# A change to a kernel

A Trainium2 kernel in raw Bass. Each change is traced through the code before it is run; then its result is given, and at the end why.

## The inputs

From the reference program:

~~~python
kernel_name = 'mk_cond_resid_d4_seqx_r4_d2e8c6'
~~~

The reference program's inputs, by name, type and shape:

~~~text
x: float32 [64, 64, 1024]
itok_B_0_15: int32 [64]
itok_B_0_2: int32 [64]
itok_B_0_7: int32 [64]
L0_cond_weights: float32 [16, 64, 64]
L1_cond_W: float32 [1024, 1024]
L1_cond_lora_A: float32 [5, 1024, 32]
L1_cond_lora_B_w: float32 [1024, 32]
L2_cond_weight: float32 [16, 1024, 1024]
L3_cond_W: float32 [1024, 1024]
L3_cond_Wr: float32 [8, 1024]
L3_cond_A: float32 [8, 16, 1024]
L3_cond_B: float32 [8, 1024, 16]
~~~

## The kernel

This version passes the check below. Parts that the changes do not touch are left out, as marked.

~~~python
from contextlib import ExitStack
import concourse.bass as bass
from concourse import mybir
ALU = mybir.AluOpType
ACT = mybir.ActivationFunctionType
F32 = mybir.dt.float32
F32R = mybir.dt.float32r
F16 = mybir.dt.float16
BF16 = mybir.dt.bfloat16
I32 = mybir.dt.int32
U32 = mybir.dt.uint32
X = mybir.AxisListType.X
ABSMAX = bass.bass_isa.ReduceOp.absmax
P = 128
EXPONENT = 0x7F800000
HI, LO = 0, 1
PASSES = [(HI, HI), (HI, LO), (LO, HI)]
TOP = 14
MEAN = 10
XTOP = TOP - MEAN
SCALE_MAX = 2.0 ** 60
WCHUNK = 2048
def cond_stack_kernel(nc, x, ids, W0, W1, A1, B1, W2, W3, A3, B3, shape_consts, out):
    B, C, D = x.shape
    NT = B * C // P
    K = D // P
    R1 = B1.shape[0]
    NL = A1.shape[2] // R1
    N1 = A1.shape[2]
    NE = A3.shape[2] - P
    N3 = A3.shape[2]
    RE = P // NE
    NA = W2.shape[0]
    WN = K * D
    BANK = 512
    HALVES = D // BANK
    assert 2 * C == P and NT * 2 == B and B >= 4 * NA
    with ExitStack() as ctx:
        def sb(name, shape, dt):
            return ctx.enter_context(nc.sbuf_tensor(name, shape, dt))
        def ps(name, shape, dt):
            return ctx.enter_context(nc.psum_tensor(name, shape, dt))
        def sem(name):
            return ctx.enter_context(nc.semaphore(name))
        w1 = sb("w1", [P, 2, WN], F16)
        w3 = sb("w3", [P, 2, WN], F16)
        w2 = sb("w2", [P, 2 * 2 * WN], F16)
# ... lines 48 to 55 stand in the diff
        parts = sb("parts", [P, 2, D], F16)
        xT = [sb(f"x{n}T", [P, 2, K, P], F16) for n in (1, 2, 3)]
        identh = sb("identh", [P, P], F16)
        consts = sb("consts", [P, P + B + 1], F32)
        ident, iotar, iotac = consts[:, 0:P], consts[0:B, P:P + B], consts[0:B, P + B:P + B + 1]
        iotae = consts[:, P:P + NE]
        ones = sb("ones", [1, P], F32)
        rowmax = sb("rowmax", [P, 3], F32)
        expo = sb("expo", [P, 3], F32)
        flip = sb("flip", [P, 3], F32)
# ... lines 66 to 82 stand in the diff
        c1 = sb("c1", [P, 1], F32)
        c3 = sb("c3", [P, 1], F32)
# ... lines 85 to 92 stand in the diff
        topf = sb("topf", [P, 8], F32)
        nmax = sb("nmax", [P, 1], F32)
# ... lines 95 to 102 stand in the diff
            at, scratch_end[0] = scratch_end[0], scratch_end[0] + cols
            assert scratch_end[0] <= D
            return scratch[0:rows, at:at + cols].bitcast(dt)
# ... lines 106 to 111 left out
        before = in_parts(B, B)
# ... lines 113 to 137 left out
        a1raw = over_w3_f32[:, 0:K * N1]
        a3raw = over_w3_f32[:, WCHUNK:WCHUNK + K * N3]
        w1raw = w2[:, 2 * WN:4 * WN].bitcast(F32)
        b1raw = xT[1][0:3 * R1].rearrange("p a k n -> p (a k n)").bitcast(F32)
        b3raw = xT[2][:, :, :, :].rearrange("p a k n -> p (a k n)").bitcast(F32)
        psY = ps("psY", [P, D], F32)
        psZ = ps("psZ", [P, D], F32)
# ... lines 145 to 151 stand in the diff
        same_ready, counted, order_ready, ordered = (
            sem(n) for n in ("same_ready", "counted", "order_ready", "ordered"))
        batch_ready, onecol_ready = sem("batch_ready"), sem("onecol_ready")
        b1_loaded, b3_loaded = sem("b1_loaded"), sem("b3_loaded")
        a_loaded = [sem("a1_loaded"), sem("a3_loaded")]
# ... lines 157 to 166 left out
        wmax_ready = sem("wmax_ready")
        wall_ready = sem("wall_ready")
        wrow_done, wrowmax_ready, wcast_done = sem("wrow_done"), sem("wrowmax_ready"), sem("wcast_done")
        wscale_ready = sem("wscale_ready")
        tmax_ready, trow_done, trowmax_ready, tcast_done = (
            sem(n) for n in ("tmax_ready", "trow_done", "trowmax_ready", "tcast_done"))
# ... lines 173 to 179 stand in the diff
        wprep_chain = sem("wprep_chain")
        tile_whi = sem("tile_whi")
        tile_wlo = sem("tile_wlo")
# ... lines 183 to 186 left out
        scale_ready = [sem(f"scale{n}_ready") for n in (1, 2, 3)]
        lo_ready = [sem(f"lo{n}_ready") for n in (1, 2, 3)]
        hi_ready = [sem(f"hi{n}_ready") for n in (1, 2, 3)]
        xT_done = [sem(f"x{n}T_done") for n in (1, 2, 3)]
        xT_ready = [sem(f"x{n}T_ready") for n in (1, 2, 3)]
        low_masked, low_ready, lowT_copied = sem("low_masked"), sem("low_ready"), sem("lowT_copied")
        top_ready, exp_ready, hg_ready, hgT_copied = (
            sem(n) for n in ("top_ready", "exp_ready", "hg_ready", "hgT_copied"))
        out_ready = sem("out_ready")
        bound_ready = [sem(f"bound{n}_ready") for n in (1, 2, 3)]
        scale_chain = [sem(f"scale{n}_chain") for n in (1, 2, 3)]
# ... lines 198 to 203 left out
        NCHUNK = WN // WCHUNK
        AT_A1, AT_W1, AT_E, AT_A3, AT_W3 = range(5)
        BY_TENSOR = 5
        UNITS = NCHUNK
# ... lines 208 to 222 left out
        def xT_of(n, u):
            return xT[0] if n == 2 and is_last(u) else xT[n]
        def on_tensor(n, u):
            return isinstance(u, int) and (u == 0 or n == 0 and u == 1 or n == 2 and is_last(u))
        def unscale_of(n, u):
            column = 3 if n == 2 and is_last(u) else n
            return unscale[:, column:column + 1]
# ... lines 230 to 236 stand in the diff
            def load_x(u, batch_of):
                if not (isinstance(u, int) and u == 0):
                    sp.wait_ge(x_ready[0], u)
                for h in range(2):
                    b = batch_of(h)
                    rows = slice(h * C, h * C + C)
                    sp.dma_start(xin[rows, :], x[bass.ds(b, 1)].rearrange("b c d -> (b c) d")
                                 ).then_inc(x_loaded, 16)
            def load_w0(u, adapter_of):
                for h in range(2):
                    rows = slice(h * C, h * C + C)
# ... lines 248 to 252 left out
            def transpose_parts(n, u):
                sp.wait_ge(hi_ready[n], u + 1)
                sp.wait_ge(lo_ready[n], u + 1)
                sp.sem_inc(transpose_due, 1)
# ... lines 257 to 264 left out
            def load_w3():
                for c in range(NCHUNK):
                    cols = slice(c * WCHUNK, c * WCHUNK + WCHUNK)
                    sp.wait_ge(whi_ready, c + 1)
                    sp.wait_ge(wlo_ready, c + 1)
                    sp.dma_start(w1raw[:, cols], W3[:, cols]).then_inc(w1_loaded[c], 16)
            def store(u):
                sp.wait_ge(out_ready, u + 1)
                for h in range(2):
                    b = sp.value_load(batch[0:1, bass.ds(2 * u + h, 1)], min_val=0, max_val=B - 1)
                    sp.dma_start(out[bass.ds(b, 1)].rearrange("b c d -> (b c) d"), x3_of(u)[h * C:h * C + C, :]
                                 ).then_inc(stored, 16)
            for n in range(3):
# ... lines 278 to 284 stand in the diff
            load_w1(0)
            load_w1(1)
            sp.wait_ge(batch_ready, 2)
# ... lines 288 to 301 stand in the diff
            store(0)
            with sp.Fori(2, NT - 1) as t:
                tile_loads(t + 1)
# ... lines 305 to 311 left out
            store(NT - 1)
            sp.wait_ge(stored, 32 * NT)
        @block.gpsimd
# ... lines 315 to 324 stand in the diff
                second, prior, _ = new_adapter(pool, t, 1)
                with pool.If(second > 0):
                    over_partitions(at_adapter(prior))
        @block.scalar
        def _(act):
            def high_parts(chunks, src, dst, n, scale_ap, done):
                for c in chunks:
                    at, m = c * WCHUNK, min(n, c * WCHUNK + WCHUNK)
                    nc.scalar.activation(dst(at, m), src[:, at:m], ACT.Copy, scale=scale_ap).then_inc(done, 1)
            def bound_chunk(c, src, n, loaded, over, column, adds=1):
                at, m = c * WCHUNK, min(n, c * WCHUNK + WCHUNK)
                act.wait_ge(*loaded)
                nc.scalar.activation(over[:, 0:m - at], src[:, at:m], ACT.Abs, accum_out=partmax[:, column:column + 1]
                                     ).then_inc(partmax_ready, adds)
            def bound_adapter(prior, over, chunks):
                i = at_adapter(prior)
                for c in chunks:
                    if c == 0:
                        act.wait_ge(wscale_ready, i)
                    else:
                        act.wait_ge(partmax_ready, i * UNITS + c)
                    bound_chunk(c, raw, WN, raw_chunks(prior)[c], over, c)
                act.drain()
# ... lines 348 to 350 left out
            def high_adapter(prior, slot, chunks):
                act.wait_ge(wscale_ready, at_adapter(prior) + 1)
                high_chunks(slot, chunks)
            def high_first_adapter(chunks):
                act.wait_ge(wscale_ready, AT_E + 1)
# ... lines 356 to 362 left out
            def row_bound(n, u):
                act.wait_ge(x_ready[n], u + 1)
                over = xT_of(n, u)[:, HI].rearrange("p k n -> p (k n)").bitcast(BF16)
                nc.scalar.activation(over, (x1, x2, x3_of(u))[n], ACT.Abs, scale=2.0 ** -MEAN,
                                     accum_out=rowmax[:, n:n + 1]).then_inc(bound_ready[n], 1)
# ... lines 368 to 374 left out
            def copy_transposed(n, u):
                act.wait_ge(xT_done[n], 2 if is_last(u) else u + 1)
                nc.scalar.copy(xT_of(n, u)[:, HI], psT[:, HI])
                nc.scalar.copy(xT_of(n, u)[:, LO], psT[:, LO]).then_inc(xT_ready[n], 16)
            def copy_high_transposed(n, u):
                act.wait_ge(xT_done[n], u + 1)
                nc.scalar.copy(xT[n][:, HI], psT[:, HI]).then_inc(xT_ready[n], 8)
            def load_adapter(prior, a):
                for c in range(NCHUNK):
                    cols = slice(c * WCHUNK, c * WCHUNK + WCHUNK)
                    act.wait_ge(whi_ready, split_before(prior) - NCHUNK + c + 1)
                    act.wait_ge(wlo_ready, split_before(prior) - NCHUNK + c + 1)
                    act.dma_start(raw[:, cols], W2[bass.ds(a, 1)].rearrange("a p n -> (a p) n")[:, cols]
                                  ).then_inc(raw_loaded[c], 16)
            def adapter_id(u, which):
# ... lines 390 to 399 stand in the diff
            def second_adapter(u):
# ... lines 401 to 407 stand in the diff
                act.wait_ge(wscale_ready, AT_W1 + 1)
                high_parts(chunks, w1raw, lambda c, m: w1[:, HI, c:m], WN, wscale[:, W1_:W1_ + 1], whi_ready)
            def high_w3(chunks):
                act.wait_ge(wscale_ready, AT_W3 + 1)
                high_parts(chunks, w1raw, lambda c, m: w3[:, HI, c:m], WN, wscale[:, W3_:W3_ + 1], fixed_hi)
            def high_small(i, raw_i, dst, n, column):
                act.wait_ge(wscale_ready, i + 1)
# ... lines 415 to 422 stand in the diff
            bound_w1(2)
            bound_w1(3)
            high_part(0, 0)
# ... lines 426 to 431 stand in the diff
            high_part(1, 0)
            high_first_adapter([0])
            copy_high_transposed(1, 0)
            high_first_adapter([1, 2])
# ... lines 436 to 448 stand in the diff
            high_w3([1])
            copy_transposed(2, 0)
            high_w3([2])
            copy_lowT(1)
            high_w3([3])
            act.wait_ge(fixed_lo, SMALL_CHUNKS + NCHUNK)
# ... lines 455 to 498 left out
        def _(dve):
            def scale_from(maxima, e, f, chain, base):
                nc.vector.tensor_scalar(f.bitcast(I32), maxima.bitcast(I32), EXPONENT, EXPONENT,
                                        ALU.bitwise_and, ALU.bitwise_xor).then_inc(chain, 1)
                nc.vector.tensor_scalar(e.bitcast(I32), maxima.bitcast(I32), EXPONENT, None,
                                        ALU.bitwise_and).then_inc(chain, 1)
                dve.wait_ge(chain, base + 2)
            WLINKS = 4
# ... lines 507 to 534 stand in the diff
                    weight_scale_of(at_adapter(prior), psU[:, CAST_AT:CAST_AT + 1], slot + SLOT)
                    adapter_low(prior, slot, [0])
            def second_scale(prior, slot):
                weight_max(at_adapter(prior), 0)
                dve.wait_ge(wall_ready, prior)
                weight_scale_of(at_adapter(prior), wall[:, 0:1], slot + SLOT)
            def low_parts(i, src, hi, lo, n, scale_ap, hi_done, hi_base, lo_done, chunks):
                dve.wait_ge(wprep_chain, i * WLINKS + WLINKS)
                dve.wait_ge(wscale_ready, i + 1)
                for j in chunks:
                    c, m = j * WCHUNK, min(n, j * WCHUNK + WCHUNK)
                    dve.wait_ge(hi_done, hi_base + j + 1)
                    nc.vector.scalar_tensor_tensor(out=lo(c, m), in0=src[:, c:m], scalar=scale_ap, in1=hi(c, m),
                                                   op0=ALU.mult, op1=ALU.subtract).then_inc(lo_done, 1)
# ... lines 549 to 560 left out
            ROWLINKS, UNSCALELINKS = 2, 2
# ... lines 562 to 570 left out
            def row_scale(n, u):
                base = u * ROWLINKS
# ... lines 573 to 575 left out
                nc.vector.tensor_scalar(scale[:, n:n + 1], f, 2.0 ** (XTOP - 1), SCALE_MAX,
                                        ALU.mult, ALU.min).then_inc(scale_ready[n], 1)
# ... lines 578 to 580 left out
            def row_unscale(n, u):
                base = u * UNSCALELINKS
                if n == 1:
                    nc.vector.tensor_tensor(w2inv[:, 0:1], winvtop[:, SLOT:SLOT + 1], notslot[:, bass.ds(u, 1)],
                                            ALU.mult).then_inc(unscale_chain, 1)
                    dve.wait_ge(unscale_chain, base + 1)
                    nc.vector.scalar_tensor_tensor(out=w2inv[:, 1:2], in0=winvtop[:, SLOT + 1:SLOT + 2],
                                                   scalar=tok[:, 2, bass.ds(u, 1)], in1=w2inv[:, 0:1],
                                                   op0=ALU.mult, op1=ALU.add).then_inc(unscale_chain, 1)
                    dve.wait_ge(unscale_chain, base + 2)
                by = (winvtop[:, W1_:W1_ + 1], w2inv[:, 1:2], winvtop[:, W3_:W3_ + 1])[n]
                nc.vector.tensor_scalar(unscale_of(n, u), expo[:, n:n + 1], 2.0 ** XTOP / SCALE_MAX, by,
                                        ALU.max, ALU.mult).then_inc(unscale_ready[n], 1)
            def split_low(n, u):
                src = rows_of(n, u)
                if n != 1 and not (isinstance(u, int) and u == 0):
                    row_unscale(n, u)
                if n == 2:
                    nc.vector.tensor_scalar(inv3[:, :], expo[:, n:n + 1], 2.0 ** XTOP / SCALE_MAX,
                                            winvtop[:, A3_:A3_ + 1], ALU.max, ALU.mult).then_inc(inv3_ready, 1)
# ... lines 601 to 611 left out
            def add_x2(u):
                dve.wait_ge(l1_done, u + 1)
                dve.wait_ge(unscale_ready[0], u + 1)
                nc.vector.scalar_tensor_tensor(out=x2, in0=psY[:, :], scalar=unscale[:, 0:1], in1=x1,
                                               op0=ALU.mult, op1=ALU.add).then_inc(x_ready[1], 1)
# ... lines 617 to 619 left out
            def add_x3(u, first):
# ... lines 621 to 624 left out
                nc.vector.scalar_tensor_tensor(out=x3_of(u), in0=psZ[:, :], scalar=unscale[:, 1:2], in1=x2,
                                               op0=ALU.mult, op1=ALU.add).then_inc(x_ready[2], 1)
            def make_out(u):
                dve.wait_ge(l3_done, u + 1)
                dve.wait_ge(unscale_ready[2], u + 1)
                nc.vector.scalar_tensor_tensor(out=x3_of(u), in0=psY[:, :], scalar=unscale_of(2, u), in1=x3_of(u),
                                               op0=ALU.mult, op1=ALU.add).then_inc(out_ready, 1)
            def make_low(u):
                dve.wait_ge(la1_done, u + 1)
                nc.vector.scalar_tensor_tensor(
                    out=lowm[:, :, :], in0=psS[:, 0:N1].rearrange("p (l r) -> p r l", l=NL), scalar=c1[:, 0:1],
                    in1=lmask[:, bass.ds(u, 1), :].to_broadcast([P, R1, NL]),
                    op0=ALU.mult, op1=ALU.mult).then_inc(low_masked, 1)
                dve.wait_ge(low_masked, u + 1)
                nc.vector.tensor_reduce(low[:, :], lowm[:, :, :], X, ALU.add).then_inc(low_chain, 1)
                dve.wait_ge(low_chain, u * 2 + 1)
# ... lines 641 to 647 stand in the diff
                choose_experts(u)
                weigh_experts(u)
                gate_rows(u)
            def choose_experts(u):
                base = u * GLINKS
                nc.vector.tensor_scalar(lbias[:, :], iotae, tok[:, 1, bass.ds(u, 1)], 5.0, ALU.is_equal, ALU.mult
                                        ).then_inc(gate_chain, 1)
                dve.wait_ge(gate_chain, base + 1)
                dve.wait_ge(la3_done, u + 1)
                dve.wait_ge(inv3_ready, u + 1)
                nc.vector.scalar_tensor_tensor(out=logits[:, :], in0=psS[:, P:N3], scalar=inv3[:, 0:1],
                                               in1=lbias[:, :],
                                               op0=ALU.mult, op1=ALU.add).then_inc(gate_chain, 1)
                dve.drain()
                nc.vector.max(top8[:, :], logits[:, :]).then_inc(gate_chain, 1)
                dve.wait_ge(gate_chain, base + 3)
                nc.vector.tensor_scalar(nmax[:, :], top8[:, 0:1], -1.0, None, ALU.mult).then_inc(top_ready, 1)
                nc.vector.max_index(topi[:, :], top8[:, :], logits[:, :]).then_inc(gate_chain, 1)
                dve.wait_ge(gate_chain, base + 4)
                nc.vector.tensor_copy(topf[:, :], topi[:, :]).then_inc(gate_chain, 1)
            def weigh_experts(u):
                base = u * GLINKS
                dve.wait_ge(exp_ready, u + 1)
                nc.vector.tensor_scalar(g[:, 1:2], g[:, 0:1], 1.0, None, ALU.add).then_inc(gate_chain, 1)
                dve.wait_ge(gate_chain, base + 6)
                nc.vector.reciprocal(g[:, 2:3], g[:, 1:2]).then_inc(gate_chain, 1)
                dve.wait_ge(gate_chain, base + 7)
# ... lines 675 to 678 left out
                dve.wait_ge(gate_chain, base + 9)
                nc.vector.tensor_scalar(gates[:, 1, :], iotae, topf[:, 1:2], g[:, 3:4], ALU.is_equal, ALU.mult
                                        ).then_inc(gate_chain, 1)
                dve.wait_ge(gate_chain, base + 10)
                nc.vector.scalar_tensor_tensor(out=gates[:, 0, :], in0=gates[:, 0, :], scalar=c3[:, 0:1],
                                               in1=gates[:, 1, :], op0=ALU.mult, op1=ALU.add
                                               ).then_inc(gate_chain, 1)
            def gate_rows(u):
                dve.wait_ge(gate_chain, u * GLINKS + GLINKS)
                nc.vector.tensor_tensor(hg[:, :].rearrange("p (e r) -> p e r", e=NE),
                                        psS[:, 0:P].rearrange("p (e r) -> p e r", e=NE),
                                        gates[:, 0, :].unsqueeze(2).to_broadcast([P, NE, RE]),
                                        ALU.mult).then_inc(hg_chain, 1)
# ... lines 692 to 698 stand in the diff
                choose_experts(t - 1)
                row_scale(1, t)
# ... lines 701 to 720 left out
            def link(ins):
                ins.then_inc(route_chain, 1)
                links[0] += 1
                dve.wait_ge(route_chain, links[0])
# ... lines 725 to 755 left out
            nc.vector.tensor_scalar(diag[:, :], ident[0:B, 0:B], keycol[:, 0:1], None, ALU.mult).then_inc(order_ready, 1)
# ... lines 757 to 791 left out
            link(nc.vector.tensor_copy(tok[:, :, :], psU[:, 0:3 * NT].rearrange("p (n t) -> p n t", n=3)))
            nc.vector.tensor_scalar(notslot[:, :], tok[:, 2, :], -1.0, 1.0, ALU.mult, ALU.add)
            for n in range(NL):
                nc.vector.tensor_scalar(lmask[:, :, n], tok[:, 0, :], float(n), 0.5, ALU.is_equal, ALU.mult)
            link(nc.vector.memset(lbias[:, :], 0.0))
            def fixed_low(i, src, n, dst, col, hi_done, before, lo_done):
                low_parts(i, src, lambda c, m: dst[:, HI, c:m], lambda c, m: dst[:, LO, c:m], n,
                          wscale[:, col:col + 1], hi_done, before, lo_done, range(-(-n // WCHUNK)))
# ... lines 800 to 834 stand in the diff
            split_adapter(AT_E, 0, 0, [0, 1])
            split_scale(0, 1)
            split_adapter(AT_E, 0, 0, [2])
            split_low(0, 1)
# ... lines 839 to 849 stand in the diff
            split_low(2, 0)
            dve.wait_ge(wprep_chain, AT_W3 * WLINKS + WLINKS)
            row_unscale(2, 0)
            low_w3([1])
            make_low(1)
# ... lines 855 to 860 stand in the diff
            last = NT - 1
            x2_and_gates(last)
            row_unscale(1, last)
            add_x3(last, False)
            row_scale(2, last)
            split_low(2, last)
            make_out(last - 1)
# ... lines 868 to 870 left out
        def _(pe):
            def layer0(u, tiles_before):
# ... lines 873 to 878 left out
                for n in range(HALVES):
                    cols = slice(n * BANK, n * BANK + BANK)
                    last = nc.tensor.matmul(psZ[:, cols], w0[:, :], xin[:, cols], start=True, stop=True)
                last.then_inc(l0_done, 1)
            def copied_before(n, u):
                if not isinstance(u, int):
# ... lines 885 to 895 stand in the diff
                pe.wait_ge(lo_ready[n], u + 1)
                if (n, u) != (0, 0):
                    pe.wait_ge(*copied_before(n, u))
                for part in (HI, LO):
                    for k in range(K):
                        last = nc.tensor.transpose(psT[:, part, k, :], parts[:, part, k * P:k * P + P], identh[:, :])
                last.then_inc(xT_done[n], 1)
            def projection(xt, w, n, done):
                for k in range(K):
                    for i, (xp, wp) in enumerate(PASSES):
                        last = nc.tensor.matmul(psS[:, 0:n], xt[:, xp, k, :], w[:, wp, k * n:k * n + n],
                                                start=(k == 0 and i == 0), stop=(k == K - 1 and i == 2))
                last.then_inc(done, 1)
# ... lines 909 to 917 left out
            FIRST, SECOND = range(K // 2), range(K // 2, K)
            def low_rank(n, terms, done):
                for i, (lhsT, b) in enumerate(terms):
                    last = nc.tensor.matmul(psY[:, n * BANK:n * BANK + BANK], lhsT, b[:, n * BANK:n * BANK + BANK],
                                            start=False, stop=(i == len(terms) - 1))
                if n == HALVES - 1:
# ... lines 924 to 930 stand in the diff
                low_rank(n, [(lowT[:, :], b1)], l1_done)
            def layer1(t, tiles_before):
# ... lines 933 to 935 left out
                projection(xT[0], a1, N1, la1_done)
# ... lines 937 to 947 left out
                pe.wait_ge(hgT_copied, t - 1)
# ... lines 949 to 953 left out
            def projection3(v, x2_next=True):
# ... lines 955 to 957 left out
                projection(xT_of(2, v), a3, N3, la3_done)
            def gated_transposes(v, x2_next=True):
                pe.wait_ge(hg_ready, v + 1)
# ... lines 961 to 967 stand in the diff
                low_rank(n, [(hgT[:, xp, :], b3[:, wp, :]) for xp, wp in PASSES], l3_done)
            def layer3(v, first):
# ... lines 970 to 983 left out
                if first:
                    pe.wait_ge(b3_ready, 1)
                for n in range(HALVES):
                    low_rank3(v, n)
            def weights2(slot, part, k, n):
                at = (slot * 2 + part) * WN + k * D + n * BANK
                return w2[:, at:at + BANK]
            def next_row(t):
                pe.wait_ge(tmax_ready, t)
# ... lines 993 to 999 stand in the diff
                    with pe.If(variant == v):
                        for k in range(K):
                            if n == 1 and k == 2 and adapter_next:
                                next_cast(t)
                            for i, (xp, wp) in enumerate(PASSES):
                                start, stop = k == 0 and i == 0, k == K - 1 and i == 2
                                cols = slice(n * BANK, n * BANK + BANK)
                                if v < 2:
                                    last = nc.tensor.matmul(psZ[:, cols], xT[1][:, xp, k, :], weights2(v, wp, k, n),
                                                            start=start, stop=stop)
                                else:
                                    for h, slot in enumerate((v - 2, 3 - v)):
                                        rows = slice(h * C, h * C + C)
                                        last = nc.tensor.matmul(psZ[rows, cols], xT[1][:, xp, k, rows],
                                                                weights2(slot, wp, k, n), start=start, stop=stop)
                        if n == HALVES - 1:
                            last.then_inc(l2_done, 1)
            def layer2_first():
                pe.wait_ge(xT_ready[1], 16)
                pe.wait_ge(x_ready[0], 2)
                for c in range(NCHUNK):
                    pe.wait_ge(whi_ready, NCHUNK + c + 1)
                    pe.wait_ge(wlo_ready, NCHUNK + c + 1)
                    for n in range(HALVES):
                        for k in blocks_of(c):
                            for i, (xp, wp) in enumerate(PASSES):
                                last = nc.tensor.matmul(psZ[:, n * BANK:n * BANK + BANK], xT[1][:, xp, k, :],
                                                        weights2(0, wp, k, n),
                                                        start=(k == 0 and i == 0), stop=(k == K - 1 and i == 2))
                last.then_inc(l2_done, 1)
# ... lines 1030 to 1046 left out
            for n in range(4):
                last = nc.tensor.matmul(psS[0:1, (n + 2) * B:(n + 3) * B], vals[:, n:n + 1], perm1h[:, :],
                                        start=True, stop=True)
            last.then_inc(sorted_done, 1)
            pe.wait_ge(ctl_ready, 1)
            for n, row in enumerate((srt[:, 2, :], srt[:, 3, :], parity[:, :])):
                for h in range(2):
# ... lines 1054 to 1060 stand in the diff
            pe.wait_ge(fixed_hi, 1)
            pe.wait_ge(fixed_lo, 1)
            pe.wait_ge(xT_ready[0], 16)
            projection(xT[0], a1, N1, la1_done)
            for c in range(NCHUNK):
                pe.wait_ge(whi_ready, c + 1)
                pe.wait_ge(wlo_ready, c + 1)
                for n in range(HALVES):
                    product(xT[0], w1, n, blocks_of(c))
            low_transpose(0)
            pe.wait_ge(b1_ready, 1)
            for n in range(HALVES):
                low_rank1(0, n)
            layer0(1, 1)
# ... lines 1075 to 1081 stand in the diff
            layer1(1, 1)
            layer3(0, True)
            layer2(1, variant, True)
# ... lines 1085 to 1154 left out
~~~

## The check

Each version is built for the chip and then run in the instruction-level simulator with its race detector on. The run must end, and the outputs must be finite and agree with the reference within bounds. A version can fail by a data race, a semaphore race, a deadlock, NaN or inf, wrong values, a read of memory that it has not written, or a refusal by the build. The simulator fills memory that was never written with NaN and refuses most reads of bytes that still belong to an earlier tile. The race detector takes semaphore waits and drains, with what follows from them, as order. Queue order serves between TensorE's matmuls and transposes, except in the row-tile case below; on another engine it does not order a compute instruction's write after an earlier compute instruction's read, whatever the distance. It also counts as data races, when nothing orders them, two engines on one PSUM bank and 32-partition quadrant, reads included; two matmuls from different row tiles of one tiling mode into one bank and quadrant; and two Pool instructions in which different Q7 cores both read or both write the same 16 partitions, the cores being counted from each operand's start partition. A wait on an engine's compute instruction covers its earlier compute instructions. Most reads of SBUF or PSUM bytes last written under another tensor's name are refused, padding included.

## Change 1, to the kernel above

~~~diff
--- before.py
+++ after.py
@@ -48,8 +48,8 @@
         raw = sb("raw", [P, WN], F32)
         a1 = sb("a1", [P, 2, K * N1], F16)
         a3 = sb("a3", [P, 2, K * N3], F16)
-        b1 = sb("b1", [3 * R1, D], F32R)
-        b3 = sb("b3", [P, 2, D], F32R)
+        b1 = sb("b1", [3 * R1, D], F16)
+        b3 = sb("b3", [P, 2, D], F16)
         w0 = sb("w0", [P, P], F32)
         xs = sb("xs", [P, 4, D], F32)
         xin, x1, x2, x3 = (xs[:, i, :] for i in range(4))
@@ -66,17 +66,17 @@
         scale = sb("scale", [P, 3], F32)
         unscale = sb("unscale", [P, 4], F32)
         inv3 = sb("inv3", [P, 1], F32)
-        NW = 6
-        W1_, A1_, W3_, A3_, SLOT = 0, 1, 2, 3, 4
-        FROM_A1, FROM_A3, FROM_W1 = 4, 5, 6
-        partmax = sb("partmax", [P, 10], F32)
-        wmax = sb("wmax", [P, 2], F32)
+        NW = 8
+        W1_, A1_, B1_, W3_, A3_, B3_, SLOT = range(7)
+        FROM_A1, FROM_B1, FROM_A3, FROM_B3, FROM_W1 = 4, 5, 6, 7, 8
+        partmax = sb("partmax", [P, 12], F32)
+        wmax = sb("wmax", [P, 3], F32)
         wall = sb("wall", [P, 1], F32)
-        wrow = sb("wrow", [1, 1], F32)
+        wrow = sb("wrow", [1, 2], F32)
         onecol = sb("onecol", [P, 1], F32)
-        waited = sb("waited", [P, 1], F32)
-        wexpo = sb("wexpo", [P, 1], F32)
-        wflip = sb("wflip", [P, 1], F32)
+        wexpo = sb("wexpo", [P, 2], F32)
+        wflip = sb("wflip", [P, 2], F32)
+        least = [sb(f"least{n}", [P, 4], F32) for n in (1, 3)]
         wscale = sb("wscale", [P, NW], F32)
         winv = sb("winv", [P, NW], F32)
         winvtop = sb("winvtop", [P, NW], F32)
@@ -85,8 +85,8 @@
         w2inv = sb("w2inv", [P, 3], F32)
         lowm = sb("lowm", [P, R1, NL], F32)
         low = sb("low", [P, R1], F32)
-        lowp = sb("lowp", [P, 3, R1], F32R)
-        lowT = sb("lowT", [3 * R1, P], F32R)
+        lowp = sb("lowp", [P, 3, R1], F16)
+        lowT = sb("lowT", [3 * R1, P], F16)
         logits = sb("logits", [P, NE], F32)
         top8 = sb("top8", [P, 8], F32)
         topi = sb("topi", [P, 8], U32)
@@ -95,8 +95,8 @@
         g = sb("g", [P, 4], F32)
         gates = sb("gates", [P, 2, NE], F32)
         hg = sb("hg", [P, P], F32)
-        hgp = sb("hgp", [P, 2, P], F32R)
-        hgT = sb("hgT", [P, 2, P], F32R)
+        hgp = sb("hgp", [P, 2, P], F16)
+        hgT = sb("hgT", [P, 2, P], F16)
         scratch = parts[:, :, :].rearrange("p a n -> p (a n)").bitcast(F32)
         scratch_end = [0]
         def in_parts(rows, cols, dt=F32):
@@ -145,7 +145,8 @@
         psT = ps("psT", [P, 2, K, P], F16)
         psS = ps("psS", [P, BANK], F32)
         psU = ps("psU", [P, BANK], F32)
-        over_x1T, over_x3T = (xT[n][:, :, :, :].rearrange("p a k n -> p (a k n)").bitcast(BF16) for n in (0, 2))
+        psUh = psU[:, :].bitcast(F16)
+        over_x1T, over_x2T, over_x3T = (xT[n][:, :, :, :].rearrange("p a k n -> p (a k n)").bitcast(BF16) for n in range(3))
         def over_w3(place):
             return w3[:, :, :].rearrange("p a n -> p (a n)")[:, place * WCHUNK:place * WCHUNK + WCHUNK].bitcast(BF16)
         ids_loaded = sem("ids_loaded")
@@ -173,7 +174,7 @@
         transpose_due = sem("transpose_due")
         partmax_ready = sem("partmax_ready")
         fixed_hi, fixed_lo = sem("fixed_hi"), sem("fixed_lo")
-        b_chain = sem("b_chain")
+        bhi_ready, b1_begun = sem("bhi_ready"), sem("b1_begun")
         b1_ready, b3_ready = sem("b1_ready"), sem("b3_ready")
         whi_ready = sem("whi_ready")
         wlo_ready = sem("wlo_ready")
@@ -230,7 +231,7 @@
         def raw_chunks(before):
             return [(semaphore, before * 16 + 16) for semaphore in raw_loaded]
         SMALL_CHUNKS = 2
-        ROW_AT, CAST_AT = 2 * P, 3 * P
+        ROW_AT, CAST_AT = P, 3 * P
         block = ctx.enter_context(nc.Block())
         @block.sync
         def _(sp):
@@ -278,7 +279,10 @@
                 sp.dma_start(idcol[:, n:n + 1], ids[n].rearrange("(b o) -> b o", o=1)).then_inc(ids_loaded, 16)
             sp.dma_start(idrow[:, :], ids[0].partition_broadcast(B)).then_inc(ids_loaded, 16)
             sp.dma_start(consts[:, :], shape_consts).then_inc(ids_loaded, 16)
+            def load_b1(i):
+                sp.dma_start(b1raw[i * R1:i * R1 + R1, :], B1).then_inc(b1_loaded if i else b1_begun, 16)
             sp.dma_start(a1raw, A1.rearrange("p k n -> p (k n)")).then_inc(a_loaded[0], 16)
+            load_b1(0)
             def load_w1(c):
                 cols = slice(c * WCHUNK, c * WCHUNK + WCHUNK)
                 sp.dma_start(w1raw[:, cols], W1[:, cols]).then_inc(w1_loaded[c], 16)
@@ -288,14 +292,14 @@
             tile_loads(0)
             load_w1(2)
             load_w1(3)
-            for i in range(3):
-                sp.dma_start(b1raw[i * R1:i * R1 + R1, :], B1).then_inc(b1_loaded, 16)
+            load_b1(1)
+            load_b1(2)
             sp.wait_ge(ctl_ready, 1)
             load_first_adapter()
             tile_loads(1)
             sp.dma_start(a3raw, A3.rearrange("p k n -> p (k n)")).then_inc(a_loaded[1], 16)
+            sp.dma_start(b3raw, B3).then_inc(b3_loaded, 16)
             load_w3()
-            sp.dma_start(b3raw, B3).then_inc(b3_loaded, 16)
             tile_loads(2)
             transpose_parts(1, 1)
             transpose_parts(0, 2)
@@ -315,10 +319,11 @@
         def _(pool):
             def over_partitions(c):
                 pool.wait_ge(wmax_ready, c + 1)
-                nc.gpsimd.tensor_tensor(wmax[:, 1:2], wmax[:, 0:1], onecol[:, :], ALU.mult)
+                nc.gpsimd.tensor_tensor(wmax[:, 2:3], wmax[:, 0:1], onecol[:, :], ALU.mult)
                 pool.drain()
-                nc.gpsimd.partition_all_reduce(wall[:, 0:1], wmax[:, 1:2], P, ABSMAX).then_inc(wall_ready, 1)
-            nc.gpsimd.memset(onecol[:, :], 1.0).then_inc(onecol_ready, 1)
+                nc.gpsimd.partition_all_reduce(wall[:, 0:1], wmax[:, 2:3], P, ABSMAX).then_inc(wall_ready, 1)
+            nc.gpsimd.memset(onecol[:, :], 1.0)
+            nc.gpsimd.memset(partmax[:, :], 0.0).then_inc(onecol_ready, 1)
             pool.drain()
             pool.wait_ge(ctl_ready, 1)
             with pool.Fori(2, NT) as t:
@@ -390,10 +395,10 @@
                 return act.value_load(ctl[0:1, (AD_1, AD_2)[which], bass.ds(u, 1)], min_val=0, max_val=NA - 1)
             def copy_lowT(u):
                 act.wait_ge(lowT_done, u + 1)
-                nc.scalar.copy(lowT[:, :], psU[0:3 * R1, 0:P]).then_inc(lowT_copied, 1)
+                nc.scalar.copy(lowT[:, :], psUh[0:3 * R1, 0:P]).then_inc(lowT_copied, 1)
             def copy_hgT(u):
                 act.wait_ge(hgT_done, u + 1)
-                nc.scalar.copy(hgT[:, :, :], psU[:, 0:2 * P].rearrange("p (a n) -> p a n", a=2)).then_inc(hgT_copied, 1)
+                nc.scalar.copy(hgT[:, :, :], psUh[:, 0:2 * P].rearrange("p (a n) -> p a n", a=2)).then_inc(hgT_copied, 1)
             def gate_exp(u):
                 act.wait_ge(top_ready, u + 1)
                 nc.scalar.activation(g[:, 0:1], top8[:, 1:2], ACT.Exp, bias=nmax[:, 0:1]).then_inc(exp_ready, 1)
@@ -401,7 +406,7 @@
                 with act.If(has_second(act, u) > 0):
                     n, prior, slot = new_adapter(act, u, 1)
                     load_adapter(prior, adapter_id(u, 1))
-                    bound_adapter(prior, over_x3T, range(NCHUNK))
+                    bound_adapter(prior, over_x2T, range(NCHUNK))
                     high_adapter(prior, slot, range(NCHUNK))
                 act.drain().then_inc(tile_whi, 1)
             def high_w1(chunks):
@@ -415,8 +420,16 @@
                 high_parts([0], raw_i, lambda c, m: dst[:, HI, c:m], n, wscale[:, column:column + 1], fixed_hi)
             def bound_w1(c):
                 bound_chunk(c, w1raw, WN, (w1_loaded[c], 16), over_w3(4 + c), FROM_W1 + c)
+            def bound_b(rows, src, loaded, over, column):
+                act.wait_ge(*loaded)
+                nc.scalar.activation(over[0:rows, 0:D], src[0:rows, :], ACT.Abs, accum_out=partmax[0:rows, column:column + 1]
+                                     ).then_inc(partmax_ready, 1)
+            def high_b(src, dst, rows, loaded, column):
+                act.wait_ge(*loaded)
+                nc.scalar.activation(dst, src, ACT.Copy, scale=wscale[0:rows, column:column + 1]).then_inc(bhi_ready, 1)
             act.wait_ge(onecol_ready, 1)
-            bound_chunk(0, a1raw, K * N1, (a_loaded[0], 16), over_w3(7), FROM_A1, UNITS)
+            bound_chunk(0, a1raw, K * N1, (a_loaded[0], 16), over_w3(7), FROM_A1, UNITS - 1)
+            bound_b(R1, b1raw, (b1_begun, 16), over_w3(6), FROM_B1)
             bound_w1(0)
             high_small(AT_A1, a1raw, a1, K * N1, A1_)
             bound_w1(1)
@@ -426,6 +439,7 @@
             high_w1([0])
             copy_high_transposed(0, 0)
             high_w1([1, 2, 3])
+            high_b(b1raw, b1[:, :], 3 * R1, (b1_loaded, 32), B1_)
             for c in range(NCHUNK):
                 bound_chunk(c, raw, WN, raw_chunks(0)[c], over_w3(4 + c), c)
             copy_lowT(0)
@@ -436,13 +450,15 @@
             high_part(0, 1)
             high_first_adapter([3])
             act.drain().then_inc(tile_whi, 2)
-            bound_chunk(0, a3raw, K * N3, (a_loaded[1], 16), over_w3(4), FROM_A3, UNITS)
+            bound_chunk(0, a3raw, K * N3, (a_loaded[1], 16), over_w3(4), FROM_A3, UNITS - 1)
+            bound_b(P, b3raw, (b3_loaded, 16), over_w3(7), FROM_B3)
             act.wait_ge(wscale_ready, AT_A3)
             act.wait_ge(partmax_ready, AT_W3 * UNITS)
             for c in range(NCHUNK):
                 bound_chunk(c, w1raw, WN, (w1_loaded[c], 32), over_w3(4 + c), FROM_W1 + c)
             copy_high_transposed(0, 1)
             high_small(AT_A3, a3raw, a3, K * N3, A3_)
+            high_b(b3raw, b3[:, HI, :], P, (b3_loaded, 16), B3_)
             act.wait_ge(fixed_lo, 2)
             high_w3([0])
             high_part(2, 0)
@@ -507,28 +523,67 @@
             def weight_max(i, column, pieces=NCHUNK):
                 dve.wait_ge(partmax_ready, i * UNITS + UNITS)
                 nc.vector.tensor_reduce(wmax[:, 0:1], partmax[:, column:column + pieces], X, ALU.max).then_inc(wmax_ready, 1)
-            def weight_scale_of(i, maxima, col):
+            def weight_scale_of(i, maxima, col, n=1):
                 base = i * WLINKS
-                scale_from(maxima, wexpo[:, :], wflip[:, :], wprep_chain, base)
-                at = bass.ds(col, 1)
-                nc.vector.tensor_scalar(winv[:, at], wexpo[:, :], 2.0 ** TOP / SCALE_MAX, 2.0 ** -TOP,
+                scale_from(maxima, wexpo[:, 0:n], wflip[:, 0:n], wprep_chain, base)
+                at = bass.ds(col, n)
+                nc.vector.tensor_scalar(winv[:, at], wexpo[:, 0:n], 2.0 ** TOP / SCALE_MAX, 2.0 ** -TOP,
                                         ALU.max, ALU.mult).then_inc(wprep_chain, 1)
-                nc.vector.tensor_scalar(winvtop[:, at], wexpo[:, :], 2.0 ** TOP / SCALE_MAX, 2.0 ** (-TOP - XTOP),
+                nc.vector.tensor_scalar(winvtop[:, at], wexpo[:, 0:n], 2.0 ** TOP / SCALE_MAX, 2.0 ** (-TOP - XTOP),
                                         ALU.max, ALU.mult).then_inc(wprep_chain, 1)
-                nc.vector.tensor_scalar(wscale[:, at], wflip[:, :], 2.0 ** (TOP - 1), SCALE_MAX,
+                nc.vector.tensor_scalar(wscale[:, at], wflip[:, 0:n], 2.0 ** (TOP - 1), SCALE_MAX,
                                         ALU.mult, ALU.min).then_inc(wscale_ready, 1)
-            def weight_scale_by_tensor(i, col, column=0, pieces=NCHUNK):
-                weight_max(i, column, pieces)
+            LEAST, MOST, MOST_TOP = 1, 2, 3
+            def scale_with_low_rank(i, maxima, col, least):
+                base = i * WLINKS
+                scale_from(maxima, wexpo[:, 0:1], wflip[:, 0:1], wprep_chain, base)
+                nc.vector.scalar_tensor_tensor(out=winv[:, col:col + 1], in0=wexpo[:, 0:1], scalar=2.0 ** -TOP,
+                                               in1=least[:, MOST:MOST + 1], op0=ALU.mult, op1=ALU.max
+                                               ).then_inc(wprep_chain, 1)
+                nc.vector.scalar_tensor_tensor(out=winvtop[:, col:col + 1], in0=wexpo[:, 0:1],
+                                               scalar=2.0 ** (-TOP - XTOP), in1=least[:, MOST_TOP:MOST_TOP + 1],
+                                               op0=ALU.mult, op1=ALU.max).then_inc(wprep_chain, 1)
+                nc.vector.scalar_tensor_tensor(out=wscale[:, col:col + 1], in0=wflip[:, 0:1], scalar=2.0 ** (TOP - 1),
+                                               in1=least[:, LEAST:LEAST + 1], op0=ALU.mult, op1=ALU.min
+                                               ).then_inc(wscale_ready, 1)
+            def low_rank_limit(a, least, room):
+                b = a + 1
+                dve.wait_ge(wprep_chain, (AT_A1 if a == A1_ else AT_A3) * WLINKS + WLINKS)
+                dve.wait_ge(wscale_ready, (AT_A1 if a == A1_ else AT_A3) + 1)
+                nc.vector.tensor_scalar(least[:, 0:1], wscale[:, a:a + 1], wscale[:, b:b + 1], 2.0 ** -room,
+                                        ALU.mult, ALU.mult)
+                link(nc.vector.tensor_scalar(least[:, MOST:MOST + 1], winv[:, a:a + 1], winv[:, b:b + 1], 2.0 ** room,
+                                             ALU.mult, ALU.mult))
+                nc.vector.tensor_scalar(least[:, LEAST:LEAST + 1], least[:, 0:1], SCALE_MAX, None, ALU.min)
+                nc.vector.tensor_scalar(least[:, MOST_TOP:MOST_TOP + 1], least[:, MOST:MOST + 1], 1.0 / SCALE_MAX,
+                                        2.0 ** -XTOP, ALU.max, ALU.mult)
+                link(nc.vector.tensor_scalar(least[:, MOST:MOST + 1], least[:, MOST:MOST + 1], 1.0 / SCALE_MAX, None,
+                                             ALU.max))
+            def row_max(i):
                 dve.wait_ge(wrow_done, i + 1)
-                nc.vector.tensor_reduce(wrow[:, :], psU[0:1, ROW_AT:ROW_AT + P], X, ALU.max).then_inc(wrowmax_ready, 1)
+                nc.vector.tensor_reduce(wrow[:, 0:1], psU[0:1, ROW_AT:ROW_AT + P], X, ALU.max).then_inc(wrowmax_ready, 1)
                 dve.wait_ge(wcast_done, i + 1)
-                weight_scale_of(i, psU[:, CAST_AT:CAST_AT + 1], col)
+            def weight_scale_by_tensor(i, col, column, least=None):
+                weight_max(i, column)
+                row_max(i)
+                if least is None:
+                    weight_scale_of(i, psU[:, CAST_AT:CAST_AT + 1], col)
+                else:
+                    scale_with_low_rank(i, psU[:, CAST_AT:CAST_AT + 1], col, least)
+            def low_rank_scales(i, col, column):
+                dve.wait_ge(partmax_ready, i * UNITS + UNITS)
+                nc.vector.tensor_copy(wmax[:, 0:2], partmax[:, column:column + 2]).then_inc(wmax_ready, 1)
+                dve.wait_ge(wrow_done, i + 1)
+                nc.vector.tensor_reduce(wrow[:, :], psU[0:1, ROW_AT:ROW_AT + 2 * P].rearrange("p (a n) -> p a n", a=2),
+                                        X, ALU.max).then_inc(wrowmax_ready, 1)
+                dve.wait_ge(wcast_done, i + 1)
+                weight_scale_of(i, psU[:, CAST_AT:CAST_AT + 2], col, 2)
             def next_scale(t, n, prior, slot):
                 with dve.If(n > 0):
                     weight_max(at_adapter(prior), 0)
                 dve.drain().then_inc(tmax_ready, 1)
                 dve.wait_ge(trow_done, t)
-                nc.vector.tensor_reduce(wrow[:, :], psU[0:1, ROW_AT:ROW_AT + P], X, ALU.max).then_inc(trowmax_ready, 1)
+                nc.vector.tensor_reduce(wrow[:, 0:1], psU[0:1, ROW_AT:ROW_AT + P], X, ALU.max).then_inc(trowmax_ready, 1)
                 with dve.If(n > 0):
                     dve.wait_ge(tcast_done, t)
                     dve.sem_inc(wall_ready, 1)
@@ -641,7 +696,7 @@
                 nc.vector.tensor_copy(lowp[:, 2, :], low[:, :])
                 nc.vector.tensor_copy(lowp[:, 0, :], low[:, :]).then_inc(low_chain, 1)
                 dve.wait_ge(low_chain, u * 2 + 2)
-                nc.vector.tensor_tensor(lowp[:, 1, :], low[:, :], lowp[:, 0, :].bitcast(F32), ALU.subtract
+                nc.vector.tensor_tensor(lowp[:, 1, :], low[:, :], lowp[:, 0, :], ALU.subtract
                                         ).then_inc(low_ready, 1)
             GLINKS = 11
             def make_gates(u):
@@ -692,7 +747,7 @@
                 dve.wait_ge(hg_chain, u * 2 + 1)
                 nc.vector.tensor_copy(hgp[:, HI, :], hg[:, :]).then_inc(hg_chain, 1)
                 dve.wait_ge(hg_chain, u * 2 + 2)
-                nc.vector.tensor_tensor(hgp[:, LO, :], hg[:, :], hgp[:, HI, :].bitcast(F32), ALU.subtract
+                nc.vector.tensor_tensor(hgp[:, LO, :], hg[:, :], hgp[:, HI, :], ALU.subtract
                                         ).then_inc(hg_ready, 1)
             def x2_and_gates(t):
                 add_x2(t)
@@ -800,35 +855,35 @@
             def low_w3(chunks):
                 low_parts(AT_W3, w1raw, lambda c, m: w3[:, HI, c:m], lambda c, m: w3[:, LO, c:m], WN,
                           wscale[:, W3_:W3_ + 1], fixed_hi, SMALL_CHUNKS, fixed_lo, chunks)
+            def low_b(src, hi, lo, rows, column, number, done):
+                dve.wait_ge(bhi_ready, number)
+                nc.vector.scalar_tensor_tensor(out=lo, in0=src, scalar=wscale[rows, column:column + 1], in1=hi,
+                                               op0=ALU.mult, op1=ALU.subtract).then_inc(done, 1)
             def prepare_b1():
-                dve.wait_ge(b1_loaded, 16 * 3)
-                link(nc.vector.tensor_copy(b1[:, :], b1raw))
-                low_rows = slice(2 * R1, 3 * R1)
-                nc.vector.tensor_tensor(b1[low_rows, :], b1raw[low_rows, :], b1[low_rows, :].bitcast(F32),
-                                        ALU.subtract).then_inc(b1_ready, 1)
+                rows = slice(2 * R1, 3 * R1)
+                low_b(b1raw[rows, :], b1[rows, :], b1[rows, :], rows, B1_, 1, b1_ready)
             def prepare_b3():
-                dve.wait_ge(b3_loaded, 16)
-                link(nc.vector.tensor_copy(b3[:, HI, :], b3raw))
-                nc.vector.tensor_tensor(b3[:, LO, :], b3raw, b3[:, HI, :].bitcast(F32),
-                                        ALU.subtract).then_inc(b3_ready, 1)
+                low_b(b3raw, b3[:, HI, :], b3[:, LO, :], slice(0, P), B3_, 2, b3_ready)
             def copy_low_transposed(n, u):
                 dve.wait_ge(xT_done[n], u + 1)
                 nc.vector.tensor_copy(xT[n][:, LO], psT[:, LO]).then_inc(xT_ready[n], 8)
-            weight_scale_by_tensor(AT_A1, A1_, FROM_A1, 1)
+            low_rank_scales(AT_A1, A1_, FROM_A1)
+            low_rank_limit(A1_, least[0], 12)
             fixed_low(AT_A1, a1raw, K * N1, a1, A1_, fixed_hi, 0, fixed_lo)
             add_x1(0)
             split_scale(0, 0)
-            weight_scale_by_tensor(AT_W1, W1_, FROM_W1)
+            weight_scale_by_tensor(AT_W1, W1_, FROM_W1, least[0])
             split_low(0, 0)
             copy_low_transposed(0, 0)
             fixed_low(AT_W1, w1raw, WN, w1, W1_, whi_ready, 0, wlo_ready)
             row_unscale(0, 0)
-            link(nc.vector.tensor_tensor(c1[:, :], wscale[:, W1_:W1_ + 1], winv[:, A1_:A1_ + 1], ALU.mult))
+            link(nc.vector.tensor_scalar(c1[:, :], wscale[:, W1_:W1_ + 1], winv[:, A1_:A1_ + 1], winv[:, B1_:B1_ + 1],
+                                         ALU.mult, ALU.mult))
             make_low(0)
             prepare_b1()
             add_x2(0)
             split_scale(1, 0)
-            weight_scale_by_tensor(AT_E, SLOT)
+            weight_scale_by_tensor(AT_E, SLOT, 0)
             split_low(1, 0)
             add_x1(1)
             copy_low_transposed(1, 0)
@@ -839,11 +894,12 @@
             split_adapter(AT_E, 0, 0, [3])
             dve.drain().then_inc(tile_wlo, 2)
             row_unscale(1, 0)
-            prepare_b3()
-            weight_scale_by_tensor(AT_A3, A3_, FROM_A3, 1)
-            weight_scale_by_tensor(AT_W3, W3_, FROM_W1)
+            low_rank_scales(AT_A3, A3_, FROM_A3)
+            low_rank_limit(A3_, least[1], 14)
+            weight_scale_by_tensor(AT_W3, W3_, FROM_W1, least[1])
             copy_low_transposed(0, 1)
             fixed_low(AT_A3, a3raw, K * N3, a3, A3_, fixed_hi, 1, fixed_lo)
+            prepare_b3()
             add_x3(0, True)
             split_scale(2, 0)
             low_w3([0])
@@ -855,6 +911,7 @@
             low_w3([2, 3])
             link(nc.vector.tensor_scalar(c3[:, :], wscale[:, W3_:W3_ + 1], winv[:, A3_:A3_ + 1], 2.0,
                                          ALU.mult, ALU.mult))
+            link(nc.vector.tensor_scalar(c3[:, :], c3[:, :], winv[:, B3_:B3_ + 1], None, ALU.mult))
             tile_step(1)
             with dve.Fori(2, NT - 1) as t:
                 tile_step(t)
@@ -885,11 +942,13 @@
                     return xT_ready[2], u * 16
                 return {(1, 0): (xT_ready[0], 16), (0, 1): (xT_ready[1], 16), (2, 0): (xT_ready[0], 32)}.get(
                     (n, u), (xT_ready[2], u * 16))
-            def over_partitions(i):
+            def over_partitions(i, columns=1):
                 pe.wait_ge(wmax_ready, i + 1)
-                nc.tensor.transpose(psU[0:1, ROW_AT:ROW_AT + P], wmax[:, 0:1], ident).then_inc(wrow_done, 1)
+                for n in range(columns):
+                    last = nc.tensor.transpose(psU[0:1, ROW_AT + n * P:ROW_AT + n * P + P], wmax[:, n:n + 1], ident)
+                last.then_inc(wrow_done, 1)
                 pe.wait_ge(wrowmax_ready, i + 1)
-                nc.tensor.matmul(psU[:, CAST_AT:CAST_AT + 1], ones[:, :], wrow[:, :], start=True, stop=True
+                nc.tensor.matmul(psU[:, CAST_AT:CAST_AT + columns], ones[:, :], wrow[:, 0:columns], start=True, stop=True
                                  ).then_inc(wcast_done, 1)
             def transposes(n, u):
                 pe.wait_ge(hi_ready[n], u + 1)
@@ -924,7 +983,7 @@
                     last.then_inc(done, 1)
             def low_transpose(t):
                 pe.wait_ge(low_ready, t + 1)
-                nc.tensor.transpose(psU[0:3 * R1, 0:P], lowp[:, :, :].rearrange("p a r -> p (a r)").bitcast(F32), ident
+                nc.tensor.transpose(psUh[0:3 * R1, 0:P], lowp[:, :, :].rearrange("p a r -> p (a r)"), identh[:, :]
                                     ).then_inc(lowT_done, 1)
             def low_rank1(t, n):
                 pe.wait_ge(lowT_copied, t + 1)
@@ -961,7 +1020,7 @@
                 if x2_next:
                     pe.wait_ge(lowT_copied, v + 2)
                 for part in (HI, LO):
-                    last = nc.tensor.transpose(psU[:, part * P:part * P + P], hgp[:, part, :].bitcast(F32), ident)
+                    last = nc.tensor.transpose(psUh[:, part * P:part * P + P], hgp[:, part, :], identh[:, :])
                 last.then_inc(hgT_done, 1)
             def low_rank3(v, n):
                 pe.wait_ge(hgT_copied, v + 1)
@@ -993,7 +1052,7 @@
                 nc.tensor.transpose(psU[0:1, ROW_AT:ROW_AT + P], wmax[:, 0:1], ident).then_inc(trow_done, 1)
             def next_cast(t):
                 pe.wait_ge(trowmax_ready, t)
-                nc.tensor.matmul(psU[:, CAST_AT:CAST_AT + 1], ones[:, :], wrow[:, :], start=True, stop=True
+                nc.tensor.matmul(psU[:, CAST_AT:CAST_AT + 1], ones[:, :], wrow[:, 0:1], start=True, stop=True
                                  ).then_inc(tcast_done, 1)
             def layer2_half(t, variant, n, adapter_next):
                 for v in range(4):
@@ -1054,7 +1113,7 @@
                     last = nc.tensor.matmul(psU[h * C:h * C + C, n * NT:n * NT + NT], ones[:, 0:C],
                                             row.rearrange("p (t h) -> p h t", h=2)[:, h, :], start=True, stop=True)
             last.then_inc(tok_done, 1)
-            over_partitions(AT_A1)
+            over_partitions(AT_A1, 2)
             layer0(0, 0)
             over_partitions(AT_W1)
             transposes(0, 0)
@@ -1075,7 +1134,7 @@
             over_partitions(AT_E)
             transposes(1, 0)
             layer2_first()
-            over_partitions(AT_A3)
+            over_partitions(AT_A3, 2)
             over_partitions(AT_W3)
             transposes(0, 1)
             variant = variant_of(1)
~~~

### Trace

1. Hunks in order.
 - b1, b3, lowp, lowT, hgp and hgT go from F32R to F16.
 - NW becomes 8, with B1_ and B3_ columns. `partmax` grows to 12 columns, `wmax` to 3, `wrow`, `wexpo` and `wflip` to 2. `least` (two [P, 4] tensors) is new and `waited` goes.
 - `psUh` is an F16 view of psU. `over_x2T` is added.
 - Semaphores `bhi_ready` and `b1_begun` replace `b_chain`. ROW_AT moves from 2P to P.
 - SP loads B1 in three parts and B3 before W3.
 - Pool uses wmax column 2 and zeroes partmax.
 - ACT copies from psUh, second_adapter bounds over xT[1], and bound_b and high_b are new.
 - DVE gains scale_with_low_rank, low_rank_limit, row_max and low_rank_scales. prepare_b1 and prepare_b3 are rewritten, and c1 and c3 include winv of B.
 - PE handles one or two wmax columns and transposes in F16 with identh.

2. Sizes. b1raw has D columns from 2*K*P/2 F32 values, so D = K*P = 1024 and K = 8. WN = 8192, NCHUNK = 4 and UNITS = 4. W1 takes partmax columns 8..11, which fits 12.

3. Does partmax_ready still count 4 per item? A1 adds `UNITS - 1` = 3 and bound_b adds 1, giving 4. W1 reaches 8, the adapter 12, A3 3 + 1 = 16, W3 20. `act.wait_ge(partmax_ready, AT_W3 * UNITS)` waits for 16, now met by the B3 bound. The counts close.

4. Is partmax column 5 defined outside the first R1 partitions? low_rank_scales copies `partmax[:, column:column + 2]` over all partitions. Pool's `memset(partmax[:, :], 0.0).then_inc(onecol_ready, 1)` writes them, and ACT waits `onecol_ready, 1` before its first bound. DVE follows through partmax_ready. Defined and ordered.

5. psU layout. lowT fills 128 F16 columns, bytes 0..255. hgT fills 256, bytes 0..511. Rows start at F32 column 128, byte 512, and two of them end at column 384. Casts take 384..385. All fit the 2 KiB bank. The Trainium skill says a 2-byte PE transpose writes pairs as words; unit step, even counts and runs that start on a 4-byte boundary put every element at its own address. Input, output and identity are all F16.

6. Bank sharing on psU. over_partitions(AT_W1) starts with `pe.wait_ge(wmax_ready, 2)`, which DVE increments after its A1 cast reads. over_partitions(AT_E) waits for 3, after add_x2(0), whose l1_done follows lowT_copied. No engine pair is left open among the printed sites.

7. B1 bytes. ACT waits `(b1_begun, 16)` in bound_b and `(b1_loaded, 32)` in high_b, so all three row groups have landed. DVE waits bhi_ready 1. The low rows 2*R1..3*R1 are rewritten in place by one elementwise instruction with equal input and output addresses. The next writes of xT[1], `copy_high_transposed(1, 0)` and `copy_low_transposed(1, 0)`, wait for xT_done[1], which PE raises after lo_ready[1], queued after prepare_b1, so the raw reads are over.

8. B3 bytes. The DMA into xT[2] now comes before load_w3. bound_b and high_b read it behind `(b3_loaded, 16)`. prepare_b3 waits bhi_ready 2 and precedes split_low(2, 0), whose lo_ready[2] comes before PE's transposes(2, 0) and so before the xT_done[2] that `copy_transposed(2, 0)`, the next write of xT[2], waits for. Closed.

9. over_w3 places. B1 uses place 6, later used by bound_w1(2); high_small's `act.wait_ge(wscale_ready, i + 1)` lies between and covers it. B3 uses place 7, reused by W3's chunk 3; the wait for partmax_ready 16 covers that. B1 needs 1024 of 2048 BF16 columns.

10. Does second_adapter's bound over xT[1] meet live x2T data? Its place in the ACT loop is within lines 455 to 498, which are left out. This stays open and carries no verdict.

11. DVE counters. Item i adds two in scale_from and two after it, in both weight_scale_of and scale_with_low_rank, so WLINKS = 4 holds. low_rank_limit for A1 waits wprep_chain 4 and wscale_ready 1; for A3 16 and 4. These also protect wexpo and wflip against the next scale_from. In low_rank_scales and row_max, wrow is rewritten only after a wcast_done wait.

12. Inside low_rank_limit on DVE, with the columns of least numbered 0, LEAST 1, MOST 2, MOST_TOP 3:
 - I1 writes column 0, with no increment.
 - I2, linked, writes column 2. link increments route_chain and waits, which covers I1 and I2.
 - I3 reads column 0 and writes column 1.
 - I4 is `tensor_scalar(least[:, MOST_TOP:MOST_TOP + 1], least[:, MOST:MOST + 1], ...)`: it reads column 2, writes column 3 and has no increment.
 - I5 is `link(nc.vector.tensor_scalar(least[:, MOST:MOST + 1], least[:, MOST:MOST + 1], ...))`: it writes column 2.
 Is I5's write ordered after I4's read? link places its wait after I5, since it takes the instruction already issued. No wait or drain stands between I4 and I5. The check says that outside TensorE queue order does not order a write after an earlier read, whatever the distance. I5's own read is in place and harmless; I4's read of the same four bytes per partition is not covered. This is an unordered read and write of SBUF, met at `low_rank_limit(A1_, least[0], 12)` and again for A3.

13. Could the detector excuse this pattern elsewhere? A3 then W3 in the earlier code rewrote wexpo after reads, but the wmax_ready to PE to wrow_done chain lay between. choose_experts and row_unscale put chain waits before their rewrites. The c3 pair uses link on both instructions. None supplies order for I4 and I5.

14. Values. The room limits give c1 at most 2^-12 and c3 at most 2 * 2^-14. With psS bounded near 2^28, low and hg stay near 2^15, inside F16. Both c1 and c3 divide by the B scale. scale_with_low_rank clamps W's scale and inverse consistently. No wrong value is seen.

15. Weighing. The write after read on `least[:, MOST]` is certain, straight-line and early in DVE's program. The xT[1] overlay is only an unseen possibility and comes later. No build refusal or deadlock shows in the printed lines. The forecast is a data race on `least` in low_rank_limit.

Verdict before the run: it fails with a data race (chance of passing: 10 in 100).

### Result

The version passed the check. It also gave the right result on a Trainium2 chip.

## Why change 1 passed

A near version failed with a semaphore race:

~~~text
SemaphoreRace: SP (I-120) increments semaphore 107:b1_loaded from 16 to 32 and is not ordered after Activation (I-597)'s wait for it >= 16, which can be met by SP (I-58) (incremented it to 16) and also by this update: on hardware the wait may pass after either.
~~~

From that version to this one:

~~~diff
--- before.py
+++ after.py
@@ -175,5 +175,5 @@
         partmax_ready = sem("partmax_ready")
         fixed_hi, fixed_lo = sem("fixed_hi"), sem("fixed_lo")
-        bhi_ready = sem("bhi_ready")
+        bhi_ready, b1_begun = sem("bhi_ready"), sem("b1_begun")
         b1_ready, b3_ready = sem("b1_ready"), sem("b3_ready")
         whi_ready = sem("whi_ready")
@@ -281,5 +281,5 @@
             sp.dma_start(consts[:, :], shape_consts).then_inc(ids_loaded, 16)
             def load_b1(i):
-                sp.dma_start(b1raw[i * R1:i * R1 + R1, :], B1).then_inc(b1_loaded, 16)
+                sp.dma_start(b1raw[i * R1:i * R1 + R1, :], B1).then_inc(b1_loaded if i else b1_begun, 16)
             sp.dma_start(a1raw, A1.rearrange("p k n -> p (k n)")).then_inc(a_loaded[0], 16)
             load_b1(0)
@@ -430,5 +430,5 @@
             act.wait_ge(onecol_ready, 1)
             bound_chunk(0, a1raw, K * N1, (a_loaded[0], 16), over_w3(7), FROM_A1, UNITS - 1)
-            bound_b(R1, b1raw, (b1_loaded, 16), over_w3(6), FROM_B1)
+            bound_b(R1, b1raw, (b1_begun, 16), over_w3(6), FROM_B1)
             bound_w1(0)
             high_small(AT_A1, a1raw, a1, K * N1, A1_)
@@ -440,5 +440,5 @@
             copy_high_transposed(0, 0)
             high_w1([1, 2, 3])
-            high_b(b1raw, b1[:, :], 3 * R1, (b1_loaded, 16 * 3), B1_)
+            high_b(b1raw, b1[:, :], 3 * R1, (b1_loaded, 32), B1_)
             for c in range(NCHUNK):
                 bound_chunk(c, raw, WN, raw_chunks(0)[c], over_w3(4 + c), c)
~~~

The easiest place to break is the count on the B1 loads. `load_b1(0)` is issued early and `load_b1(1)`, `load_b1(2)` much later, while ACT's `bound_b` needs only the first. Here `.then_inc(b1_loaded if i else b1_begun, 16)` gives the first its own semaphore. `b1_begun` gets one increment and is awaited at 16. `b1_loaded` gets two and is awaited only at their total, `(b1_loaded, 32)`, so each wait needs every increment its semaphore ever gets.

The near version put all three on `b1_loaded`. Its message names SP (I-120) raising it from 16 to 32, unordered after Activation (I-597)'s wait for 16, which I-58 or I-120 could meet. By the printed lines these are `load_b1(1)`, `load_b1(0)` and the wait in `bound_b`, the only wait for 16 on `b1_loaded` in the diff. The rule is the message's; the Trainium skill's DMA page adds that in-flight DMAs sharing one semaphore can fill a count before the earlier one has landed.

The blamed write to `least[:, MOST:MOST + 1]` raised no message. The Trainium skill's VectorE page describes a pipeline flush after each op, but adds that a next op that is not held starts earlier. The right result on the chip shows only that no harm came of it there. Why the detector accepts the pair is not shown; likely because the writer also reads those bytes itself.

The trace in hindsight. Step 12 went wrong. It took "does not order a write after an earlier read" as certain to report the two tail instructions of `low_rank_limit`. It assumed, unchecked, that the writer's own read of `least[:, MOST:MOST + 1]` changes nothing; step 15 then called the fault certain. The printed code shows that the writer reads exactly the bytes it overwrites; that may make the pair a special case, and it left the certainty unearned.

Step 7 quoted `(b1_begun, 16)` and `(b1_loaded, 32)` but asked only whether the rows had landed, never whether another increment could meet either wait. That question is the one that decides the near version.

Step 2 derives D = 1024 from `b1raw`, which gives only K*P = D. The number is right for other reasons: `high_w1([1, 2, 3])` after `high_w1([0])` fixes four chunks, so WN = K*D = 8192.

To carry over. When DMAs issued at different times feed one consumer in stages, check that each wait needs every increment its semaphore can have received by then, or that the increments it does not count are ordered after the wait or after the increments it counts. Do not call a same-engine write after read certain when the writer also reads those bytes in place.
